# A change to a kernel

A Trainium2 kernel in Tile for eight cores. Each change is traced through the code before it is run; then its result is given, and at the end why.

## The inputs

From the reference program:

~~~python
kernel_name = 'mk_xattn_seq_d1_seqx_r2_3674f1'
~~~

The reference program's inputs, by name, type and shape, before any split over the cores:

~~~text
x: bfloat16 [16, 256, 2048]
ctx_4096: bfloat16 [16, 256, 2048]
mask_Bx1x4096_ff1: bfloat16 [16, 1, 2048]
L0_xattn_W_in: bfloat16 [768, 256]
L0_xattn_b_in: bfloat16 [768]
L0_xattn_W_out: bfloat16 [256, 256]
L0_xattn_b_out: bfloat16 [256]
~~~

## The kernel

This version passes the check below.

~~~python
import ml_dtypes
import numpy as np
import concourse.bass as bass
import concourse.tile as tile
from concourse import libnrt, mybir
BF = mybir.dt.bfloat16
F32 = mybir.dt.float32
ACTF = mybir.ActivationFunctionType
ALU = mybir.AluOpType
PSUM = bass.MemoryType.PSUM
POOL, SP = mybir.EngineType.Pool, mybir.EngineType.SP
STEPS = 8
TOK = 512
C = 256
SCALE = 1.0 / float(np.sqrt(32.0))
EPS = 1e-5
SAFE = (1e-25, 1e20)
def input_shard_spec():
    act = ("core_a", None, ("core_b", "hbm"))
    return {"x": act, "ctx_4096": act, "mask_Bx1x4096_ff1": act}
def _routes():
    arms = [libnrt.ArmIdentity(k, n=128) for k in range(128)]
    return {a.logical: a.pa for a in arms}
def kernel(tc, ins, outs):
    nc = tc.nc
    x, ctx, msk = ins["x"], ins["ctx_4096"], ins["mask_Bx1x4096_ff1"]
    w_in, b_in = ins["L0_xattn_W_in"], ins["L0_xattn_b_in"]
    w_out, b_out = ins["L0_xattn_W_out"], ins["L0_xattn_b_out"]
    out = outs[0]
    pa_of = _routes()
    eye = np.eye(128, dtype=np.float32)
    sel = np.zeros((8, 32, 4), np.float32)
    for r in range(8):
        for q in range(4):
            for s in range(4):
                sel[r, (r // 4 * 4 + q) * 4 + s, s] = 1.0 / 2048.0
    eye_d = nc.inline_tensor(eye, name="eye_const")
    eyeb_d = nc.inline_tensor(eye.astype(ml_dtypes.bfloat16), name="eyeb_const")
    sel_d = nc.inline_tensor(sel, name="sel_const")
    from contextlib import ExitStack
    with ExitStack() as es:
        def pool(name, bufs, **k):
            return es.enter_context(tc.tile_pool(name=name, bufs=bufs, **k))
        cst = pool("cst", 1)
        big = pool("big", 1)
        wk = pool("wk", 2)
        ps_s = pool("ps_s", 4, space=PSUM)
        ps_p = pool("ps_p", 2, space=PSUM)
        ra = [big.tile([128, 2, 4, TOK], BF, name=f"ra{p}") for p in range(STEPS)]
        rb = [big.tile([128, 2, 4, TOK], BF, name=f"rb{p}") for p in range(STEPS)]
        gat = [cst.tile([32, 128], F32, name=f"gat{p}") for p in range(STEPS)]
        gatf = cst.tile([8, 16], F32, name="gatf")
        cc = es.enter_context(tc.collective(
            replica_groups=[list(range(8))],
            shared_outs=[t[:] for t in ra] + [t[:] for t in rb] + [t[:] for t in gat] + [gatf[:]],
            sems=4 * STEPS + 1,
        ))
        es.enter_context(tc.manual_schedule(engines={mybir.EngineType.PE, mybir.EngineType.Activation, mybir.EngineType.DVE, POOL, SP}))
        win = cst.tile([128, 6, C], BF, name="win")
        wout = cst.tile([128, 2, C], BF, name="wout")
        idf = cst.tile([128, 128], F32, name="idf")
        bt = cst.tile([8, 128], BF, name="bt")
        mrow = cst.tile([32, 128], BF, name="mrow")
        mqr = cst.tile([32, 2, 64], BF, name="mqr")
        mb = cst.tile([128, STEPS, TOK], BF, name="mb")
        selt = cst.tile([32, 4], F32, name="selt")
        ctall = big.tile([128, STEPS, 2, TOK], BF, name="ctall")
        xall = big.tile([128, STEPS, 2, TOK], BF, name="xall")
        ct = [ctall[:, p] for p in range(STEPS)]
        xt = [xall[:, p] for p in range(STEPS)]
        def load(eng, dst, src, p):
            eng.dma_start(out=dst[p], in_=src[p].rearrange("(k p) t -> p k t", p=128))
        idb = cst.tile([128, 128], BF, name="idb")
        zero = cst.tile([128, 256], BF, name="zero")
        warm = cst.tile([128, 1], BF, name="warm")
        mq_src = msk.rearrange("b o (jj jp c q) -> c (b o jj) jp q", jj=2, jp=2, c=2, q=64)
        nc.vector.memset(zero[:], 0.0)
        nc.sync.dma_start(out=win[:, 0:4], in_=w_in[0:512].rearrange("(m p) c -> p m c", p=128))
        nc.scalar.dma_start(out=idb[:], in_=eyeb_d[:, :])
        load(nc.scalar, ct, ctx, 0)
        nc.scalar.activation(warm[:], zero[:, 0:1], ACTF.Exp)
        nc.sync.dma_start(out=win[:, 4:6], in_=w_in[512:768].rearrange("(m p) c -> p m c", p=128))
        nc.sync.dma_start(out=bt[0:6, :], in_=b_in.rearrange("(m p) -> m p", p=128))
        nc.sync.dma_start(out=bt[6:8, :], in_=b_out.rearrange("(m p) -> m p", p=128))
        nc.sync.dma_start(out=mrow[:], in_=msk.rearrange("b o (j t) -> (b o j) t", t=128))
        for c2 in range(2):
            nc.sync.dma_start(out=mqr[c2 * 16:(c2 + 1) * 16], in_=mq_src[c2])
        nc.sync.dma_start(out=wout[:], in_=w_out.rearrange("(m p) c -> p m c", p=128))
        load(nc.sync, ct, ctx, 1)
        nc.sync.dma_start(out=mb[:, 0:1], in_=msk[0:1].rearrange("b o t -> o b t").broadcast_to([128, 1, TOK]))
        load(nc.sync, xt, x, 0)
        nc.sync.dma_start(out=idf[:], in_=eye_d[:, :])
        load(nc.sync, ct, ctx, 2)
        load(nc.sync, xt, x, 1)
        pid = nc.sync.partition_id()
        nc.sync.dma_start(out=selt[:], in_=sel_d[bass.ds(pid, 1)].rearrange("o r s -> (o r) s"))
        for p in range(3, STEPS):
            load(nc.sync, ct, ctx, p)
            if p == 3:
                nc.sync.dma_start(out=mb[:, 1:8], in_=msk[1:8].rearrange("b o t -> o b t").broadcast_to([128, 7, TOK]))
            load(nc.sync, xt, x, p - 1)
        load(nc.sync, xt, x, STEPS - 1)
        mh = cst.tile([128, 2], F32, name="mh")
        nc.gpsimd.memset(mh[:], -0.5)
        hot = ps_s.tile([128, 256], F32, name="hot", tag="s")
        for _ in range(12):
            nc.tensor.matmul(hot[:], zero[:, 0:128], zero[:], start=True, stop=True)
        wT = cst.tile([128, 2, 768], BF, name="wT")
        woT = cst.tile([128, 2, C], BF, name="woT")
        for g in range(2):
            for kt in range(2):
                n = 4 if g == 0 else 2
                t = ps_s.tile([128, 2, 512], BF, name="tw", tag="s")
                for m in range(n):
                    nc.tensor.transpose(t[:, 0, m * 128:(m + 1) * 128], win[:, g * 4 + m, kt * 128:(kt + 1) * 128], idb[:])
                eng = nc.vector.tensor_copy if kt == 0 else nc.scalar.copy
                eng(wT[:, kt, g * 512:g * 512 + n * 128], t[:, 0, 0:n * 128])
        bcol_ps = ps_s.tile([128, 8], BF, name="bcolp", tag="s")
        nc.tensor.transpose(bcol_ps[:], bt[:], idb[0:8, 0:8])
        bcol = cst.tile([128, 8], F32, name="bcol")
        bvb = cst.tile([128, 2], BF, name="bvb")
        nc.vector.tensor_copy(bcol[:], bcol_ps[:])
        nc.vector.tensor_copy(bvb[:], bcol_ps[:, 4:6])
        m01 = cst.tile([32, 2, 64], F32, name="m01")
        anyk = cst.tile([32, 2], F32, name="anyk")
        meff = cst.tile([32, 2, 64], BF, name="meff")
        mk = cst.tile([128, STEPS, 4], F32, name="mk")
        mq = cst.tile([128, 2, STEPS, 2], F32, name="mq")
        b2 = cst.tile([128, 2], F32, name="b2")
        def masks():
            nc.vector.tensor_scalar(out=m01[:], in0=mrow[:].rearrange("r (c k) -> r c k", c=2), scalar1=0.0, scalar2=None, op0=ALU.is_gt)
            nc.vector.tensor_reduce(out=anyk[:], in_=m01[:], axis=mybir.AxisListType.X, op=ALU.max)
            nc.vector.tensor_scalar(out=anyk[:], in0=anyk[:], scalar1=-1.0, scalar2=1.0, op0=ALU.mult, op1=ALU.add)
            nc.vector.tensor_tensor(out=meff[:], in0=m01[:], in1=anyk[:].unsqueeze(2).broadcast_to([32, 2, 64]), op=ALU.max)
        def masks2():
            mk_ps = ps_s.tile([128, 64], BF, name="mkp", tag="s")
            nc.tensor.transpose(mk_ps[:, 0:32], meff[:].rearrange("r c k -> r (c k)"), idb[0:32, 0:32])
            nc.tensor.transpose(mk_ps[:, 32:64], mqr[:].rearrange("r c k -> r (c k)"), idb[0:32, 0:32])
            nc.vector.tensor_copy(mk[:].rearrange("p a b -> p (a b)"), mk_ps[:, 0:32])
            nc.vector.tensor_copy(mq[:].rearrange("p a b c -> p (a b c)"), mk_ps[:, 32:64])
        def outweights():
            t = ps_s.tile([128, 2, 512], BF, name="two", tag="s")
            for kt in range(2):
                for m in range(2):
                    nc.tensor.transpose(t[:, kt, m * 128:(m + 1) * 128], wout[:, m, kt * 128:(kt + 1) * 128], idb[:])
            nc.vector.tensor_copy(woT[:], t[:, :, 0:C])
        def outbias():
            b2_ps = ps_s.tile([128, 2], F32, name="b2p", tag="s")
            for m in range(2):
                for kt in range(2):
                    nc.tensor.matmul(b2_ps[:, m:m + 1], woT[:, kt, m * 128:(m + 1) * 128], bvb[:, kt:kt + 1],
                                     start=(kt == 0), stop=(kt == 1), skip_group_check=True)
            nc.vector.tensor_add(b2[:], b2_ps[:], bcol[:, 6:8])
        base = 0
        ones = cst.tile([128, 16], F32, name="ones")
        nc.gpsimd.memset(ones[:], 1.0)
        Q, K, V, A, U, ATT, RM, UB, ST, TOT, MV, M2, RS = ({} for _ in range(13))
        rc = cst.tile([128, STEPS, 2, 2, 8], F32, name="rc")
        def residual(p):
            for h in range(2):
                nc.gpsimd.tensor_tensor(out=xt[p][:, h], in0=BM[p][:, h], in1=xt[p][:, h], op=ALU.add)
        def biasmask(p):
            bm = BM[p] = wk.tile([128, 2, TOK], BF, name="bm", bufs=1)
            for h in range(2):
                nc.vector.tensor_scalar(out=bm[:, h], in0=mb[:, p], scalar1=b2[:, h:h + 1], scalar2=None, op0=ALU.mult)
        def vones(p):
            V[p] = [wk.tile([128, 3, 8, 33], BF, name="v"), wk.tile([128, 1, 8, 33], BF, name="v3")]
            for t, js in ((V[p][0], slice(0, 3)), (V[p][1], slice(3, 4))):
                nc.gpsimd.tensor_copy(t[:, :, :, 32:33], mk[:, p, js].unsqueeze(2).unsqueeze(3).broadcast_to([128, js.stop - js.start, 8, 1]))
        def proj(p, m):
            ps = ps_s.tile([128, TOK], F32, name="qk", tag="s")
            for kt in range(2):
                nc.tensor.matmul(ps[:], wT[:, kt, m * 128:(m + 1) * 128], ct[p][:, kt], start=(kt == 0), stop=(kt == 1))
            return ps
        def qproj(p):
            Q[p] = wk.tile([128, 2, TOK], BF, name="q", bufs=1)
            ps = Qp.get(p) or [proj(p, m) for m in range(2)]
            for m in range(2):
                nc.vector.tensor_scalar(out=Q[p][:, m], in0=ps[m][:], scalar1=bcol[:, m:m + 1], scalar2=None, op0=ALU.add)
        def kproj(p):
            K[p] = wk.tile([128, 2, TOK], BF, name="k", bufs=1)
            kproj_half(p, 0)
        def krest(p):
            kproj_half(p, 1)
        def kproj_half(p, m):
            ps = proj(p, m + 2)
            nc.scalar.copy(K[p][:, m], ps[:])
        def vproj(p):
            pair = None if p else ps_p.tile([128, 2, 2, C], F32, name="vp0", tag="p")
            tiles = []
            for jj in range(2):
                ps = ps_s.tile([128, 2, C], F32, name="vp", tag="s") if p else pair[:, jj]
                tiles.append(ps)
                for jp in range(2):
                    j = jj * 2 + jp
                    for kt in range(2):
                        nc.tensor.matmul(ps[:, jp], ct[p][:, kt, j * 128:(j + 1) * 128], wT[:, kt, 512:768], start=(kt == 0), stop=(kt == 1), skip_group_check=True)
            for j in range(3):
                src = tiles[j // 2][:, j % 2].rearrange("p (h d) -> p h d", h=8)
                if p:
                    nc.scalar.activation(V[p][0][:, j, :, 0:32], src, ACTF.Copy, scale=mk[:, p, j:j + 1])
                else:
                    nc.vector.tensor_scalar(out=V[p][0][:, j, :, 0:32], in0=src, scalar1=mk[:, p, j:j + 1], scalar2=None, op0=ALU.mult)
            nc.vector.tensor_scalar(out=V[p][1][:, 0, :, 0:32], in0=tiles[1][:, 1].rearrange("p (h d) -> p h d", h=8), scalar1=mk[:, p, 3:4], scalar2=None, op0=ALU.mult)
        def scores(p):
            s = [ps_s.tile([128, 4, 2, 64], F32, name="sc", tag="s") for _ in range(4)]
            A[p] = [wk.tile([128, 4, 2, 64], BF, name=f"a{rr}") for rr in range(4)]
            q, k = Q[p], K[p]
            for j in range(4):
                for hf in range(2):
                    for c2 in range(2):
                        for r in range(4):
                            tk = slice((2 * j + c2) * 64, (2 * j + c2 + 1) * 64)
                            nc.tensor.matmul(s[r][c2 * 64:(c2 + 1) * 64, j, hf], k[32 * r:32 * r + 32, hf, tk], q[32 * r:32 * r + 32, hf, tk],
                                             start=True, stop=True, skip_group_check=True)
            for rr in range(4):
                nc.scalar.activation(A[p][rr][:], s[rr][:], ACTF.Exp, scale=SCALE)
        def values(p):
            a, v = A[p], V[p]
            UB[p] = [ps_p.tile([128, 2, 512], F32, name="u", tag="p") for jj in range(2)]
            U[p] = [t[:, :, 0:264].rearrange("p c (h d) -> p c h d", h=8) for t in UB[p]]
            for jj in range(2):
                for h in range(8):
                    for jp in range(2):
                        for c2 in range(2):
                            j = jj * 2 + jp
                            nc.tensor.matmul(U[p][jj][jp * 64:(jp + 1) * 64, c2, h], a[h % 4][c2 * 64:(c2 + 1) * 64, j, h // 4],
                                             v[j // 3][c2 * 64:(c2 + 1) * 64, j % 3, h], start=True, stop=True, skip_group_check=True)
        def sums_recip(p):
            for jj in range(2):
                nc.vector.reciprocal(rc[:, p, jj].unsqueeze(3), U[p][jj][:, :, :, 32:33])
        def query_mask(p):
            RM[p] = wk.tile([128, 2, 2, 8], F32, name="rm")
            nc.vector.tensor_tensor(out=RM[p][:], in0=rc[:, p], in1=mq[:, :, p].rearrange("p c j -> p j c").unsqueeze(3).broadcast_to([128, 2, 2, 8]), op=ALU.mult)
        def scale0(p):
            ATT[p] = [wk.tile([128, 2, 8, 32], BF, name=f"att{jj}", bufs=1) for jj in range(2)]
            scale_rows(p, 0)
        def scale1(p):
            scale_rows(p, 1)
        def scale_rows(p, jj):
            nc.vector.tensor_tensor(out=ATT[p][jj][:], in0=U[p][jj][:, :, :, 0:32], in1=RM[p][:, jj].unsqueeze(3).broadcast_to([128, 2, 8, 32]), op=ALU.mult)
        def turn(p):
            tp = ps_p.tile([128, 2, 2, 512], BF, name="tp", tag="p")
            for jj in range(2):
                for c2 in range(2):
                    for ch in range(2):
                        tv = tp[:, jj, ch, 0:256].rearrange("p (j c q) -> p c j q", j=2, c=2)
                        nc.tensor.transpose(tv[:, c2], ATT[p][jj][:, c2].rearrange("p h d -> p (h d)")[:, ch * 128:(ch + 1) * 128], idb[:])
            for jj in range(2):
                nc.scalar.copy(ct[p][:, :, jj * 256:(jj + 1) * 256], tp[:, jj, :, 0:256])
        def outproj(p):
            ST[p] = wk.tile([128, 4], F32, name="st")
            ps = ps_p.tile([128, 2, TOK], F32, name="op", tag="p")
            for jj in range(2):
                tk = slice(jj * 256, (jj + 1) * 256)
                for m in range(2):
                    for kt in range(2):
                        nc.tensor.matmul(ps[:, m, tk], woT[:, kt, m * 128:(m + 1) * 128], ct[p][:, kt, tk], start=(kt == 0), stop=(kt == 1), skip_group_check=True)
            for m in range(2):
                nc.vector.scalar_tensor_tensor(out=ra[p][:, m, 0], in0=ps[:, m], scalar=0.0, in1=xt[p][:, m], op0=ALU.add, op1=ALU.add, accum_out=ST[p][:, m:m + 1])
        def squares(p):
            for m in range(2):
                junk = wk.tile([128, TOK], BF, name="junk", bufs=1)
                nc.scalar.activation(junk[:], ra[p][:, m, 0], ACTF.Square, accum_out=ST[p][:, 2 + m:3 + m])
        def sums(p):
            stp = ps_s.tile([4, 128], F32, name="stp", tag="s")[:]
            nc.tensor.transpose(stp, ST[p][:], idf[:])
            return stp
        def cast(p):
            sts = wk.tile([4, 128], F32, name="sts")
            COPY[p] = nc.vector.tensor_copy(sts[:], done["sums", p])
            return cc.remote_dma_broadcast_einops(gat[p][:], sts[:], remote_sem=cc.sems[base + p], repeat="R p f -> S (R p) f")
        def moments(p):
            cc.wait_inc(cc.sems[base + p], done["cast", p], acquire=[gat[p][:]])
            TOT[p] = ps_s.tile([128, 4], F32, name="tot", tag="s")
            nc.tensor.matmul(TOT[p][:], gat[p][:], selt[:], start=True, stop=True)
        def moments1(p):
            mv = MV[p] = wk.tile([128, 4], F32, name="mv")
            nc.vector.tensor_copy(mv[:], TOT[p][:])
        def moments2(p):
            m2 = M2[p] = wk.tile([128, 2], F32, name="m2")
            nc.vector.tensor_tensor(out=m2[:], in0=MV[p][:, 0:2], in1=MV[p][:, 0:2], op=ALU.mult)
        def moments3(p):
            var = wk.tile([128, 2], F32, name="var")
            nc.vector.scalar_tensor_tensor(out=var[:], in0=MV[p][:, 2:4], scalar=EPS, in1=M2[p][:], op0=ALU.add, op1=ALU.subtract)
            rs = RS[p] = wk.tile([128, 2], F32, name="rs")
            nc.gpsimd.tensor_tensor(out=rs[:], in0=var[:], in1=mh[:], op=ALU.pow)
        def norm(p):
            for m in range(2):
                nc.vector.tensor_scalar(out=ra[p][:, m, 0], in0=ra[p][:, m, 0], scalar1=MV[p][:, m:m + 1], scalar2=RS[p][:, m:m + 1], op0=ALU.subtract, op1=ALU.mult)
        ov = out.rearrange("n (h c) (r t) -> n c h r t", h=2, r=4)
        def send(p):
            for arm in tc.SwitchCoreId([POOL], n=128):
                rank = arm.logical % 8
                if rank:
                    to = pa_of[arm.logical - rank]
                    dst = ra[p][:, :, rank] if rank < 4 else rb[p][:, :, rank - 4]
                    for h in range(2):
                        cc.remote_dma(dst[:, h], ra[p][:, h, 0], remote_sem=cc.sems[base + STEPS + p], pid=to.pnc, routing_id=to.rid,
                                      dma_engine_mask=libnrt.get_dma_mask_from_physical(arm.pa.phys, to.phys))
                else:
                    n_inc = 2 * sum(bin(libnrt.get_dma_mask_from_physical(pa_of[arm.logical + r].phys, arm.pa.phys)).count("1") for r in range(1, 8))
                    cc.wait_inc(cc.sems[base + STEPS + p], n_inc, acquire=[ra[p][:], rb[p][:]])
        def store(p):
            for arm in tc.SwitchCoreId([SP], n=128):
                if arm.logical % 8 == 0:
                    for t, b in ((ra, p), (rb, 8 + p)):
                        st = nc.sync.dma_start(out=ov[b], in_=t[p][:])
                        if t is rb and p + 2 in COPY:
                            tc.add_manual_dep(st.ins, COPY[p + 2].ins.name, mybir.DependencyInfo(mybir.DependencyClass.Sync, mybir.DependencyReason.DATA), reason="exchange first")
        def scores_max(p):
            kb = wk.tile([128, 4, 64], F32, name="kb", tag="junk", bufs=1)
            for c2 in range(2):
                rows = slice(c2 * 64, (c2 + 1) * 64)
                key = mb[rows, p].rearrange("p (j c k) -> p c j k", j=4, c=2)[:, c2]
                nc.vector.tensor_scalar(out=kb[rows], in0=key, scalar1=0.0, scalar2=None, op0=ALU.is_gt)
                nc.vector.tensor_scalar(out=kb[rows], in0=kb[rows], scalar1=1.0, scalar2=1e9, op0=ALU.subtract, op1=ALU.mult)
            A[p] = [wk.tile([128, 4, 2, 64], BF, name=f"a{rr}") for rr in range(4)]
            q, k = Q[p], K[p]
            s = [ps_s.tile([128, 4, 2, 64], F32, name="sc", tag="s") for _ in range(4)]
            for j in range(4):
                for hf in range(2):
                    for c2 in range(2):
                        for r in range(4):
                            tk = slice((2 * j + c2) * 64, (2 * j + c2 + 1) * 64)
                            nc.tensor.matmul(s[r][c2 * 64:(c2 + 1) * 64, j, hf], q[32 * r:32 * r + 32, hf, tk], k[32 * r:32 * r + 32, hf, tk],
                                             start=True, stop=True, skip_group_check=True)
            for r in range(4):
                sb = wk.tile([128, 4, 2, 64], F32, name="sb", tag="bm", bufs=1)
                mx = wk.tile([128, 4, 2], F32, name="mx")
                an = win[:, 0:2].rearrange("p m c -> p (m c)").rearrange("p (j f k) -> p j f k", j=4, f=2)
                for hf in range(2):
                    nc.vector.scalar_tensor_tensor(out=sb[:, :, hf], in0=s[r][:, :, hf], scalar=SCALE, in1=kb[:], op0=ALU.mult, op1=ALU.add)
                nc.vector.tensor_reduce(out=mx[:], in_=sb[:], axis=mybir.AxisListType.X, op=ALU.max)
                nc.vector.tensor_tensor(out=sb[:], in0=sb[:], in1=mx[:].unsqueeze(3).broadcast_to([128, 4, 2, 64]), op=ALU.subtract)
                nc.scalar.activation(an, sb[:], ACTF.Exp)
                at = ps_p.tile([128, 4, 2, 64], BF, name="atp", tag="p")
                for j in range(4):
                    for hf in range(2):
                        for c2 in range(2):
                            rows = slice(c2 * 64, (c2 + 1) * 64)
                            nc.tensor.transpose(at[rows, j, hf], an[rows, j, hf], idb[rows, rows])
                nc.vector.tensor_copy(A[p][r][:], at[:])
        cnt = cst.tile([128, 1], F32, name="cnt")
        def check():
            good = wk.tile([128, 2, STEPS * 32], BF, name="good", tag="att0", bufs=1)
            every = rc[:].rearrange("p a b c d -> p (a b c d)")
            nc.vector.tensor_scalar(out=good[:, 0], in0=every, scalar1=SAFE[0], scalar2=None, op0=ALU.is_ge)
            nc.vector.scalar_tensor_tensor(out=good[:, 0], in0=every, scalar=SAFE[1], in1=good[:, 0], op0=ALU.is_le, op1=ALU.mult, accum_out=cnt[:])
        def verdict():
            row = ps_s.tile([1, 16], F32, name="row", tag="s")
            nc.tensor.matmul(row[:], cnt[:], ones[:], start=True, stop=True)
            rows = cst.tile([1, 16], F32, name="rows")
            nc.vector.tensor_copy(rows[:], row[:])
            inc = cc.remote_dma_broadcast_einops(gatf[:], rows[:], remote_sem=cc.sems[4 * STEPS], repeat="R p f -> S (R p) f")
            cc.wait_inc(cc.sems[4 * STEPS], inc, acquire=[gatf[:]])
            tot = ps_s.tile([1, 1], F32, name="votes", tag="s")
            nc.tensor.matmul(tot[:], gatf[:, 0:1], ones[0:8, 0:1], start=True, stop=True)
            bad = cst.tile([1, 1], mybir.dt.int32, name="bad")
            nc.vector.tensor_scalar(out=bad[:], in0=tot[:], scalar1=8.0 * 128 * STEPS * 32 - 0.5, scalar2=None, op0=ALU.is_lt)
            return nc.values_load(bad[:], min_val=0, max_val=1)
        N = STEPS
        COPY, Qp, BM = {}, {}, {}
        done = {}
        def once(f, p, *a):
            if 0 <= p < N and (f.__name__, p) not in done:
                done[f.__name__, p] = f(p, *a)
        def stats(p):
            for f in (moments, moments1, moments2, moments3):
                once(f, p)
        def weigh(p):
            for f in (sums_recip, query_mask, scale0, scale1):
                once(f, p)
        masks()
        once(qproj, 0)
        once(kproj, 0)
        once(krest, 0)
        masks2()
        once(vones, 0)
        once(vproj, 0)
        once(scores, 0)
        outweights()
        once(vones, 1)
        once(qproj, 1)
        once(kproj, 1)
        once(values, 0)
        weigh(0)
        once(krest, 1)
        once(vproj, 1)
        once(turn, 0)
        outbias()
        once(biasmask, 0)
        once(residual, 0)
        for i in range(1, N):
            once(vones, i + 1)
            once(scores, i)
            once(outproj, i - 1)
            once(squares, i - 1)
            once(qproj, i + 1)
            once(kproj, i + 1)
            once(values, i)
            once(krest, i + 1)
            once(sums_recip, i)
            once(query_mask, i)
            once(scale0, i)
            once(scale1, i)
            once(vproj, i + 1)
            once(moments, i - 2)
            once(moments1, i - 2)
            once(moments2, i - 2)
            once(moments3, i - 2)
            once(sums, i - 1)
            once(cast, i - 1)
            once(turn, i)
            for p in (1, i + 1):
                once(biasmask, p)
            once(norm, i - 2)
            once(send, i - 2)
            for p in (1, i + 1):
                once(residual, p)
            once(store, i - 3)
        check()
        once(outproj, N - 1)
        once(squares, N - 1)
        stats(N - 2)
        once(sums, N - 1)
        once(cast, N - 1)
        once(norm, N - 2)
        once(send, N - 2)
        once(store, N - 3)
        once(store, N - 2)
        stats(N - 1)
        once(norm, N - 1)
        once(send, N - 1)
        once(store, N - 1)
        with tc.If(verdict() != 0, preferred_fallthrough_block=False):
            base = 2 * STEPS
            for d in (done, COPY, Qp, Q, K, V, A, U, ATT, RM, UB, ST, TOT, MV, M2, RS):
                d.clear()
            for p in range(N):
                nc.vector.memset(rb[p][0:1, 0, 0, 0:1], 0.0)
                load(nc.sync, ct, ctx, p)
                once(qproj, p)
                once(kproj, p)
                once(krest, p)
                once(vones, p)
                once(vproj, p)
                scores_max(p)
                once(values, p)
                weigh(p)
                once(turn, p)
                once(outproj, p)
                once(squares, p)
                once(sums, p)
                once(cast, p)
                stats(p)
                once(norm, p)
                once(send, p)
                COPY.clear()
                once(store, p)
~~~

## The check

Each version is built for the chip and then run in the instruction-level simulator with its race detector on. The run must end, and the outputs must be finite and agree with the reference within bounds. A version can fail by a data race, a semaphore race, a deadlock, NaN or inf, wrong values, a read of memory that it has not written, or a refusal by the build. The simulator fills memory that was never written with NaN and refuses most reads of bytes that still belong to an earlier tile. Tile gives a tile its slot at its first write; tiles of one tag take their slots in the order in which the code first writes them, while other ready work may be reordered; a deadlock over slots is found when the kernel is built.

## Change 1, to the kernel above

~~~diff
--- before.py
+++ after.py
@@ -154,15 +154,18 @@
         base = 0
         ones = cst.tile([128, 16], F32, name="ones")
         nc.gpsimd.memset(ones[:], 1.0)
-        Q, K, V, A, U, ATT, RM, UB, ST, TOT, MV, M2, RS = ({} for _ in range(13))
+        Q, K, V, A, U, ATT, RM, UB, ST, TOT, MV, M2, RS, VT = ({} for _ in range(14))
         rc = cst.tile([128, STEPS, 2, 2, 8], F32, name="rc")
         def residual(p):
             for h in range(2):
                 nc.gpsimd.tensor_tensor(out=xt[p][:, h], in0=BM[p][:, h], in1=xt[p][:, h], op=ALU.add)
         def biasmask(p):
-            bm = BM[p] = wk.tile([128, 2, TOK], BF, name="bm", bufs=1)
             for h in range(2):
-                nc.vector.tensor_scalar(out=bm[:, h], in0=mb[:, p], scalar1=b2[:, h:h + 1], scalar2=None, op0=ALU.mult)
+                biasmask_half(p, h)
+        def biasmask_half(p, h):
+            if p not in BM:
+                BM[p] = wk.tile([128, 2, TOK], BF, name="bm", bufs=1)
+            nc.vector.tensor_scalar(out=BM[p][:, h], in0=mb[:, p], scalar1=b2[:, h:h + 1], scalar2=None, op0=ALU.mult)
         def vones(p):
             V[p] = [wk.tile([128, 3, 8, 33], BF, name="v"), wk.tile([128, 1, 8, 33], BF, name="v3")]
             for t, js in ((V[p][0], slice(0, 3)), (V[p][1], slice(3, 4))):
@@ -201,7 +204,11 @@
                     nc.scalar.activation(V[p][0][:, j, :, 0:32], src, ACTF.Copy, scale=mk[:, p, j:j + 1])
                 else:
                     nc.vector.tensor_scalar(out=V[p][0][:, j, :, 0:32], in0=src, scalar1=mk[:, p, j:j + 1], scalar2=None, op0=ALU.mult)
-            nc.vector.tensor_scalar(out=V[p][1][:, 0, :, 0:32], in0=tiles[1][:, 1].rearrange("p (h d) -> p h d", h=8), scalar1=mk[:, p, 3:4], scalar2=None, op0=ALU.mult)
+            VT[p] = tiles
+            if not p:
+                vlast(p)
+        def vlast(p):
+            nc.vector.tensor_scalar(out=V[p][1][:, 0, :, 0:32], in0=VT[p][1][:, 1].rearrange("p (h d) -> p h d", h=8), scalar1=mk[:, p, 3:4], scalar2=None, op0=ALU.mult)
         def scores(p):
             s = [ps_s.tile([128, 4, 2, 64], F32, name="sc", tag="s") for _ in range(4)]
             A[p] = [wk.tile([128, 4, 2, 64], BF, name=f"a{rr}") for rr in range(4)]
@@ -263,7 +270,7 @@
                 junk = wk.tile([128, TOK], BF, name="junk", bufs=1)
                 nc.scalar.activation(junk[:], ra[p][:, m, 0], ACTF.Square, accum_out=ST[p][:, 2 + m:3 + m])
         def sums(p):
-            stp = ps_s.tile([4, 128], F32, name="stp", tag="s")[:]
+            stp = TOT[p - 1][0:4, 128:256] if p - 1 in TOT else ps_s.tile([4, 128], F32, name="stp", tag="s")[:]
             nc.tensor.transpose(stp, ST[p][:], idf[:])
             return stp
         def cast(p):
@@ -272,11 +279,11 @@
             return cc.remote_dma_broadcast_einops(gat[p][:], sts[:], remote_sem=cc.sems[base + p], repeat="R p f -> S (R p) f")
         def moments(p):
             cc.wait_inc(cc.sems[base + p], done["cast", p], acquire=[gat[p][:]])
-            TOT[p] = ps_s.tile([128, 4], F32, name="tot", tag="s")
-            nc.tensor.matmul(TOT[p][:], gat[p][:], selt[:], start=True, stop=True)
+            TOT[p] = ps_s.tile([128, 256], F32, name="tot", tag="s")
+            nc.tensor.matmul(TOT[p][:, 0:4], gat[p][:], selt[:], start=True, stop=True, skip_group_check=True)
         def moments1(p):
             mv = MV[p] = wk.tile([128, 4], F32, name="mv")
-            nc.vector.tensor_copy(mv[:], TOT[p][:])
+            nc.vector.tensor_copy(mv[:], TOT[p][:, 0:4])
         def moments2(p):
             m2 = M2[p] = wk.tile([128, 2], F32, name="m2")
             nc.vector.tensor_tensor(out=m2[:], in0=MV[p][:, 0:2], in1=MV[p][:, 0:2], op=ALU.mult)
@@ -387,6 +394,7 @@
         weigh(0)
         once(krest, 1)
         once(vproj, 1)
+        once(vlast, 1)
         once(turn, 0)
         outbias()
         once(biasmask, 0)
@@ -398,6 +406,9 @@
             once(squares, i - 1)
             once(qproj, i + 1)
             once(kproj, i + 1)
+            if i == 1:
+                once(biasmask, 1)
+                once(residual, 1)
             once(values, i)
             once(krest, i + 1)
             once(sums_recip, i)
@@ -406,18 +417,21 @@
             once(scale1, i)
             once(vproj, i + 1)
             once(moments, i - 2)
-            once(moments1, i - 2)
-            once(moments2, i - 2)
-            once(moments3, i - 2)
             once(sums, i - 1)
             once(cast, i - 1)
+            once(moments1, i - 2)
+            if i + 1 < N:
+                once(vlast, i + 1)
+            once(moments2, i - 2)
             once(turn, i)
-            for p in (1, i + 1):
-                once(biasmask, p)
+            if i + 1 < N:
+                biasmask_half(i + 1, 0)
+            once(moments3, i - 2)
+            if i + 1 < N:
+                biasmask_half(i + 1, 1)
             once(norm, i - 2)
             once(send, i - 2)
-            for p in (1, i + 1):
-                once(residual, p)
+            once(residual, i + 1)
             once(store, i - 3)
         check()
         once(outproj, N - 1)
@@ -445,6 +459,8 @@
                 once(krest, p)
                 once(vones, p)
                 once(vproj, p)
+                if p:
+                    once(vlast, p)
                 scores_max(p)
                 once(values, p)
                 weigh(p)
@@ -457,4 +473,5 @@
                 once(norm, p)
                 once(send, p)
                 COPY.clear()
+                TOT.clear()
                 once(store, p)
~~~

### Trace

1. The diff, hunk by hunk.
 - A dict `VT` is added, and `biasmask` becomes two calls of `biasmask_half`. The SBUF tag `bm` keeps its one buffer.
 - `vproj` stores `VT[p] = tiles`, and the DVE scaling of key block 3 becomes `vlast`.
 - `sums` writes its transpose into `TOT[p - 1][0:4, 128:256]` when that tile exists.
 - `moments` allocates `[128, 256]` F32 and fills columns 0:4, and `moments1` reads 0:4.
 - In the prologue, `vlast(1)` follows `vproj(1)`.
 - In the loop, `biasmask`/`residual` of 1 move before `values(1)`. `sums`/`cast` precede `moments1`. `vlast`, the bias halves and `moments2`/`moments3` are interleaved.
 - The If body gains `vlast` for p > 0 and `TOT.clear()`.

2. New names. `VT` is set in `vproj` before any `vlast`. For p = 0, `pair[:, jj]` is a view of a ps_p tile, and `VT[0][1][:, 1]` is the same operand as the removed line. `BM = {}` is assigned before the first call of `biasmask`. `if p not in BM` allocates at half 0 and half 1 reuses the tile. Each p in 0..7 gets both halves once: 0 in the prologue, 1 at i = 1, then i+1 = 2..7.

3. Is V's last block written before `values(p)` reads it? `v[j // 3]` with j = 3 reads `V[p][1]`. `vlast(0)` runs inside `vproj(0)`, `vlast(1)` runs in the prologue, and iteration i issues `vlast(i+1)` while `values(i+1)` is in iteration i+1. At i = 6, `vlast(7)` is issued; at i = 7 none is needed. In the If body, p = 0 goes through `vproj` and the rest through `once(vlast, p)`, with `done` cleared. Column 32 of the same tile is filled by `vones` at disjoint bytes. Every read has a writer.

4. Which tile does `sums` use? At i = 1 `moments(-1)` is skipped, so `sums(0)` takes its own `stp` tile. At i = 2 `moments(0)` makes `TOT[0]`, then `sums(1)` writes rows 0:4, columns 128:256 of it. At i = 7 the pair is `moments(5)`, `sums(6)`. In the tail `stats(6)` creates `TOT[6]` and `sums(7)` uses it. The tile is 256 × 4 = 1024 bytes, within one 2 KiB bank; the slice starts at byte 512 and is 512 bytes long. `cast` reads exactly the written `[4, 128]`, and `moments1` reads exactly columns 0:4. Columns 4:128 have no reader.

5. Does the transpose harm the sums beside it? The totals matmul has `start=True, stop=True`, so nothing is added to it later. The fp32 transpose that follows can clear written bits of the whole bank in quadrant 0. The Trainium skill's PSUM page states that first_mm clears bits and not data, so columns 0:4 remain readable. `moments1` therefore gets the right values.

6. Could PE and DVE meet in this bank? In the loop the PE order is matmul, transpose; DVE then does `cast`, which needs the transpose, and afterwards `moments1`. No PE write to this tile remains. In the tail the order differs: `moments1(6)` reads 0:4 and the transpose of `sums(7)` comes later on PE. The columns are disjoint, but both accesses belong to one tensor in one bank, and Tile's bank tracker serializes two engines on one bank within a tensor. The same tracker orders the ACT read of `tiles[1][:, 0]` and the DVE read in `vlast`. No collision is left.

7. Do the four slots of tag `s` still suffice? Iteration i ≥ 2 first-writes four `sc`, two `qk` for q, one for k, one for krest, two `vp`, then one `tot`: eleven. When `tot` is wanted, the four before it are k, krest, vp0 and vp1. The k tile is freed by the ACT copy in `kproj_half`, which needs no later PE work. vp1 is now held until `vlast(i+1)`, behind `cast(i-1)` and `moments1(i-2)` on DVE. `cast` needs the `sums` transpose, which now takes no new slot and only follows `moments` on PE. Its `ST` comes from `squares(i-1)`, earlier on ACT. The next four `sc` tiles need vp1 and `tot` freed; `vlast` and `moments1` wait on no later PE instruction. At i = 1, `stp` instead of `tot` takes the slot and `cast(0)` frees it before `vlast(2)`. There is no cycle.

8. Could the single `bm` buffer deadlock? `biasmask_half(1, 0)` waits for `residual(0)`, already issued on Pool. At the end of i = 1, `biasmask_half(2, 0)` waits for `residual(1)`, issued on Pool before `values(1)`. For i = 2 to 6, half 0 of i+1 waits for `residual(i)`, issued at the end of iteration i-1, from i = 3 on behind `send(i-3)`. That send may wait on rank 0 for other cores, whose `norm(i-3)` stands earlier on their DVE. Nothing there waits for iteration i.

9. Is the moved statistics chain consistent? DVE runs `cast(i-1)`, `moments1`, `vlast`, `moments2`, half 0, the `var` line, half 1, `norm(i-2)`. `pow` on Pool follows `var`, and `norm` reads `RS` after it. `mv`, `m2` and `rs` each have two buffers and are consumed within the iteration. Pool now issues the broadcast of `sts` before `pow`; the broadcast depends only on `cast`. `moments(i-2)` waits on its own semaphore, `cc.sems[base + p]`, fed by the `cast` of the previous iteration on all cores, so increment counts are unchanged. `COPY[i-1]` is still set before `store(i-3)` asks for it.

10. Is the early `residual(1)` ready? `xt[1]` and `mb[:, 1:8]` are SP loads with no dependency on compute, and `b2` comes from `outbias`. `outproj(1)` reads `xt[1]` at i = 2, after it. The operands are SBUF only, legal for GpSimd.

11. If body: `TOT` is in the cleared list, and `sums(0)` allocates. `TOT.clear()` ends each trip, so `sums(p)` always takes a fresh tile. `VT` is overwritten by each `vproj`. `BM` is not used there.

12. Weighing: the riskiest new access is the transpose into `TOT[p - 1][0:4, 128:256]` next to live totals. It is closed by disjoint columns and data surviving a bit clear, and, between PE and DVE, by `cast` preceding `moments1` on DVE in the loop and by Tile's bank tracker in the tail. The longer hold of vp1 is closed by the slot count of step 7. No fault is found, so the forecast is a pass.

Verdict before the run: it passes the check (chance of passing: 88 in 100).

### Result

The version passed the check.

## Why change 1 passed

A near version deadlocked:

~~~text
concourse.bass_interp.DeadlockException: Deadlock detected!
Tile sc_5015 (needed by I-5019, InstMatmult from kernel.py::333) is waiting for a slot of tag 's' of pool 'ps_s' (bufs=4); all of that tag's slots are held by sc_5012, sc_5013, sc_5014, tot_4679.
If the tiles on a line above must be live at the same time, raise bufs= for their tag or give some of them another tag.
Core 0, ins I-5020, InstMatmult from kernel.py::333 deadlocked waiting for instruction I-5019, InstMatmult from kernel.py::333 to start in instruction I-5020
Core 0, ins I-5021, InstMatmult from kernel.py::333 deadlocked waiting for instruction I-5020, InstMatmult from kernel.py::333 to start in instruction I-5021
[cut]
~~~

From that version to this one:

~~~diff
--- before.py
+++ after.py
@@ -395,4 +395,5 @@
         once(krest, 1)
         once(vproj, 1)
+        once(vlast, 1)
         once(turn, 0)
         outbias()
@@ -473,3 +474,4 @@
                 once(send, p)
                 COPY.clear()
+                TOT.clear()
                 once(store, p)
~~~

The riskiest place is the fallback under `verdict()`, where tag `s` has four slots. `scores_max` first-writes four `sc` tiles in one matmul sweep before any is read, so it needs all four. `moments(p)` makes `TOT[p]` near the end of a trip. `sums(p + 1)` would write into that tile through `TOT[p - 1][0:4, 128:256] if p - 1 in TOT`, keeping it live past the next `scores_max`. `sums` needs `outproj`, which needs those scores, so the wait is circular. `TOT.clear()` ends each trip, `sums` then takes its own `stp`, and `tot` is released after `moments1`.

The near version lacks that line, and its message fits: the fourth `sc` (`sc_5015`) waits while `sc_5012`, `sc_5013`, `sc_5014` and `tot_4679` hold tag `s`. Line 333 is likely the matmul in `scores_max`. In the main loop `moments(i - 2)` and `sums(i - 1)` share one iteration, so no `scores` falls between them.

The near version also lacks `once(vlast, 1)`. The loop's `vlast(i + 1)` starts at 2, so `values(1)` would read block 3 unwritten (not run). The rule, that a tile holds its slot until its last access, is shown by the message and the code.

On a chip. No chip run of this version is shown, and a pass in the simulator leaves that open.

The trace in hindsight. Step 11 decided it: `TOT.clear()` gives `sums` a fresh tile. It did not name the deadlock that this prevents, and step 7 left the fallback's slots uncounted. Step 3 correctly closed `once(vlast, 1)`.

False steps:
- Step 7, "iteration i ≥ 2 first-writes ... eleven": 4+2+1+1+2+1 = 11 holds for i = 2 to 6. At i = 7 `once` skips p = 8, leaving four `sc` and one `tot`, five.
- Step 8, "That send may wait on rank 0 for other cores": `cc.wait_inc` by default executes nothing and holds no engine; later accesses to its `acquire=` buffers wait.

The pass settles, for the simulator, the doubts about slots and the shared `tot` bank.

To carry over. When a change lets a later step write into a tile made by an earlier trip, count the tag's slots on every path that calls both, fallback included, with that tile held across each stage that needs all the slots at once.
